# Transformer layer: multi-head attention and block-quantized gated feed-forward network

A Trainium2 kernel in raw Bass, and a series of changes to it. Each change is traced through the code, then its result is given.

The kernel runs as blocks in which each of the five engines has its own instruction stream and explicit semaphores order them. `attention_block` walks 16 batches: `batch(0)`, a `Fori` loop over the middle ones, and the last ones peeled with integer indices. PE writes scores, weighted values and transposes into a ring of PSUM banks ordered by `TILES_IN_RING`, and `room` yields the waits that free a bank before its next tile. Beside the attention work, FFN weights go three slabs at a time from `slabs` through `w_raw`, are quantized by DVE, Pool and ACT, and return to `slabs_kept`. After `batch(B - 2)` SP loads the quantized weights into `splits` and `xn` for `ffn_block`.

## The inputs

The reference program's inputs, by name, type and shape:

~~~text
L0_attn_x: float32 [16, 512, 256]
L0_attn_w_att_val: float32 [16, 16, 16]
L0_attn_wv_w: float32 [256, 256]
L0_attn_wv_b: float32 [256]
L0_attn_out_w: float32 [256, 256]
L0_attn_out_b: float32 [256]
L0_ffn_w_gate: float32 [704, 256]
L0_ffn_w_up: float32 [704, 256]
L0_ffn_w_down: float32 [256, 704]
~~~

## The kernel

This version passes the check below. Parts that the changes do not touch are left out, as marked.

~~~python
import concourse.bass as bass
from concourse import mybir
from contextlib import ExitStack
F32 = mybir.dt.float32
F32R = mybir.dt.float32r
ALU = mybir.AluOpType
ACT = mybir.ActivationFunctionType
AX = mybir.AxisListType
P = 128
B, T, E = 16, 512, 256
H, D = 16, 16
I = 704
TT = T // P
TILES = B * TT
HALVES = E // P
HH = H // HALVES
QUAD = 4
QUADS = H // QUAD
PAIRS = 2
ROWS = 2
BLK = 16
VW = 32
KM = 4 * D
STORES = (4 + 2) * 16
SLABS = 2 * I // P * HALVES + HALVES * ((I + P - 1) // P)
UNIT = 3
UNITS = B - 2
FK = [(k * P, min(P, I - k * P)) for k in range((I + P - 1) // P)]
CH = I // 2
SHIFT_MIN = 2.0 ** 22 + 2
TIE_DOWN = 1.0 - 2.0 ** -22
SCALE_MIN = 1e-12
EPS = 1e-5
def spread(ap, n):
    return ap.unsqueeze(2).broadcast_to([ap.shape[0], ap.shape[1], n])
def blocks(ap):
    return ap.rearrange("p (k n) -> p k n", n=BLK)
def normalized(dve, xn_row, x_row, mean, rstd):
    return dve.tensor_scalar(xn_row.rearrange("p (a d h) -> p a d h", d=D, h=HH),
                             x_row.rearrange("p o (a h d) -> p (o a) d h", d=D, h=HH),
                             mean, rstd, ALU.subtract, ALU.mult)
def wait(eng, semaphore, count):
    if not (isinstance(count, int) and count <= 0):
        eng.wait_ge(semaphore, count)
def rounds(eng, body, first, loop, last, unroll=2):
    for n in range(first, unroll * loop[0]):
        body(n, n % 2)
    with eng.Fori(*loop) as b:
        for u in range(unroll):
            body(unroll * b + u, u % 2)
    for n in range(unroll * loop[1], last):
        body(n, n % 2)
def build(nc, x, w_att, wv_w, wv_b, out_w, out_b, w_gate, w_up, w_down, out):
    def dram(name, shape, dt):
        return nc.dram_tensor(name, shape, dt, kind="Internal").ap()
    x_rows = dram("x_rows", [B, HALVES, 4, D, HH, T], F32)
    q_rows = dram("q_rows", [B, HALVES, 2, D, HH, T], F32)
    max_rows = dram("max_rows", [B * QUADS, 2 * QUAD * TT, TT, 32], F32)
    slabs = dram("slabs", [UNITS * UNIT + 4, P, P], F32)
    slabs_kept = dram("slabs_kept", [UNITS * UNIT, P, P], F32)
    whole = ExitStack()
    with whole:
        def sb(name, shape, dt=F32, ctx=whole):
            return ctx.enter_context(nc.sbuf_tensor(name, shape, dt))
        x_all = sb("x_all", [P, TILES, E])
        ident = sb("ident", [P, P])
        xn = sb("xn", [P, TT, E])
        splits = sb("splits", [P, 4, HALVES, T], F32R)
# ... lines 69 to 76 left out
        sems = {n: whole.enter_context(nc.semaphore(n)) for n in
# ... lines 78 to 96 left out
def ffn_weights(xn, splits):
    flat = splits[:, :, :, :].rearrange("p k a t -> p (k a t)").bitcast(F32)
    n = HALVES * 2 * I
    full = I // P
    down = [flat[:, n + k * E:n + (k + 1) * E] for k in range(full)] + [xn[:, k, :] for k in range(len(FK) - full)]
    return flat[:, 0:n].rearrange("p (a c) -> p a c", a=HALVES), down
def row_tile(tile, m):
    return tile[KM * m:KM * m + KM, :, :]
def load_stacks(sp, b, g, x_stack, q_stack, x_rows, q_rows, stored, stack_loaded):
    a, h0 = g * QUAD // HH, g * QUAD % HH
    sp.wait_ge(stored[a], STORES * (b + 1))
    for m in range(ROWS):
        h = h0 + PAIRS * m
        src = x_rows[bass.ds(b, 1), a, :, :, h:h + PAIRS, :]
        sp.dma_start(row_tile(x_stack[g], m).bitcast(F32),
                     src.rearrange("o k d h t -> (o k d) h t")).then_inc(stack_loaded[g], 16)
        src = q_rows[bass.ds(b, 1), a, :, :, h:h + PAIRS, :]
        for k in range(2):
            sp.dma_start(row_tile(q_stack[g], m)[2 * D * k:2 * D * k + 2 * D, :, :].bitcast(F32),
                         src.rearrange("o k d h t -> (o k d) h t")).then_inc(stack_loaded[g], 16)
def first_block(nc, ctx, x, w_att, wv_w, wv_b, out_w, out_b,
                xn, splits, v_dense, stats, mean_var, rstd, minus_half, eps, ident, x_all, out_T, out_bias,
                x_rows, q_rows, sems, qw_cols, vw_T, v_bias, q_stack, x_stack):
    def sb(name, shape, dt=F32):
        return ctx.enter_context(nc.sbuf_tensor(name, shape, dt))
    def pb(name, shape):
        return ctx.enter_context(nc.psum_tensor(name, shape, F32))
    def sem(name):
        return ctx.enter_context(nc.semaphore(name))
# ... lines 126 to 147 left out
    TURNS = [([vw_dh[:, n, a * P:(a + 1) * P] for a in range(HALVES) for n in range(HALVES)],
# ... lines 149 to 151 left out
    with nc.Block() as block:
        @block.sync
        def _(sp):
            def load_x(at, n, loaded):
                sp.dma_start(x_all[:, at * TT:(at + n) * TT, :],
                             x[at:at + n].rearrange("b (s p) e -> p (b s) e", p=P)).then_inc(loaded, 16)
            def store(a, dst, rows):
                for k, t in enumerate(rows):
                    sp.dma_start(dst[0:1, a, k].rearrange("o d h t -> (o d h) t"), t[:, a, :].bitcast(F32))\
                      .then_inc(stored[a], 16)
# ... lines 162 to 197 left out
        def _(act):
# ... lines 199 to 217 left out
            for a in range(HALVES):
                act.wait_ge(q_made, a + 1)
                act.activation(qh[:, a, :], q_bank[a][:, :], ACT.Copy, scale=D ** -0.5).then_inc(qh_done, 1)
            move(1)
        @block.tensor
# ... lines 223 to 249 left out
        def _(dve):
            def statistics(d):
                wait(dve, mv_done, TT * d)
                for s in range(TT):
                    dve.bn_stats(stats[:, s, :], x_all[:, d * TT + s:d * TT + s + 1, :]).then_inc(bn_done, 1)
            def aggregate(d):
                dve.wait_ge(bn_done, TT * (d + 1))
                wait(dve, xn_done, TT * d)
                for s in range(TT):
                    dve.bn_aggr(mean_var[:, s, :], stats[:, s, :]).then_inc(mv_done, 1)
# ... lines 260 to 266 left out
            def low_x(a):
                dve.wait_ge(xh_done, a + 1)
                dve.wait_ge(x_copied, a + 1)
                dve.tensor_tensor(xl[:, a, :], raw[:, a, :], xh[:, a, :].bitcast(F32), ALU.subtract)\
                   .then_inc(xl_done, 1)
# ... lines 272 to 297 left out
def attention_block(nc, ctx, x, max_rows, w_gate, w_up, w_down, slabs, slabs_kept,
# ... lines 299 to 301 left out
    def sb(name, shape, dt=F32):
        return ctx.enter_context(nc.sbuf_tensor(name, shape, dt))
    def pb(name, shape):
        return ctx.enter_context(nc.psum_tensor(name, shape, F32))
    def sem(name):
        return ctx.enter_context(nc.semaphore(name))
# ... lines 308 to 335 left out
    STACK = ROWS * 3 * 16
# ... lines 337 to 343 left out
    misc_ready, kept_used, sum_used, recip_done = (
        sem(n) for n in ("misc_ready", "kept_used", "sum_used", "recip_done"))
    w_copied, w_loaded, w_stored = sem("w_copied"), sem("w_loaded"), sem("w_stored")
    w_peak, w_scaled, w_inverted, w_tied, w_in_units, w_magnified, w_shifted, w_unshifted, w_quantized = (
        sem(n) for n in ("w_peak", "w_scaled", "w_inverted", "w_tied", "w_in_units", "w_magnified",
                         "w_shifted", "w_unshifted", "w_quantized"))
    LAST = B * QUADS - 1
    IN_STEP = {(0, 1): ("x0", "rows3"), (0, 3): ("q0", "x1", "turn0"), (1, 1): ("weights", "rows0"), (1, 3): ("v0", "turn1"),
               (2, 1): ("q1", "rows1"), (2, 3): ("proj0",), (3, 1): ("v1",), (3, 3): ("proj1", "rows2")}
    ALL = [kind for kinds in IN_STEP.values() for kind in kinds]
    PREPARE = ("x0", "q0", "x1", "q1", "v0", "v1")
    FINISH = ("rows3", "turn0", "turn1", "proj0", "proj1")
    BY_ACT = [kind for kind in ALL if kind[0] in "xqw" or kind[:4] == "turn"]
    BY_DVE = [kind for kind in ALL if kind not in BY_ACT]
    TILES_IN_RING = []
    for g in range(QUADS):
        for j in range(TT):
            TILES_IN_RING += [("max", g, QUAD * j + k) for k in range(QUAD)]
            if j % 2 == 0:
                TILES_IN_RING.append(("pv", g, j // 2))
            else:
                TILES_IN_RING += IN_STEP[g, j]
    TILES_IN_RING += [None] * (-len(TILES_IN_RING) % len(ring))
    AT = {tile: n for n, tile in enumerate(TILES_IN_RING) if tile}
    def bank(tile):
        return ring[AT[tile] % len(ring)]
    def stands(kind, b):
        if not isinstance(b, int):
            return True
        if b < 0 or b > B:
            return False
        return {0: kind not in FINISH and kind != "weights", B - 1: kind not in PREPARE and kind != "weights",
                B: kind in FINISH}.get(b, True)
    def use(kind, b, kinds=ALL):
        order = [k for k in kinds if stands(k, b)]
        if isinstance(b, int):
            before = sum(stands(k, n) for n in range(b) for k in kinds)
        else:
            before = len(kinds) * b - sum(not stands(k, 0) for k in kinds)
        return before + order.index(kind)
    def uses_before(b, kinds):
        if isinstance(b, int):
            return sum(stands(k, n) for n in range(b) for k in kinds)
        return len(kinds) * b - sum(not stands(k, 0) for k in kinds)
# ... lines 388 to 405 left out
    def room(tiles, b):
        counts, sample = {}, {}
        for tile in tiles:
            n, c, probe = AT[tile], b, b if isinstance(b, int) else 2
            while True:
                n -= len(ring)
                if n < 0:
                    n, c, probe = n + len(TILES_IN_RING), c - 1, probe - 1
                if isinstance(b, int) and c < -1:
                    break
                if in_ring(TILES_IN_RING[n], c):
                    semaphore, count = emptied(TILES_IN_RING[n], c)
                    size = emptied(TILES_IN_RING[n], probe)[1]
                    if semaphore not in counts or size > sample[semaphore]:
                        counts[semaphore], sample[semaphore] = count, size
                    break
        return list(counts.items())
    def prepared(c):
        return not isinstance(c, int) or c < B
    def quantizing(b):
        return not isinstance(b, int) or b < UNITS
    STATS = [(1, 0), (1, 1), (1, 2), (2, 0)]
    AGGREGATE = (2, 1)
    WEIGHTS = {(1, 0): "peak", (1, 1): "scale", (1, 2): "invert", (2, 0): "shift", (2, 1): "unshift"}
    POOL_STEP = {(0, 0): ("maxima", "values0", "halves", "x0"), (0, 1): ("values1",), (0, 3): ("values2",),
                 (1, 0): ("maxima", "q0", "values3"), (1, 1): ("halves", "x1"),
                 (1, 2): ("tie", "units"), (2, 0): ("maxima",),
                 (2, 1): ("halves",), (2, 2): ("deviation", "quantized"), (2, 3): ("q1",), (3, 0): ("maxima", "normal0"),
                 (3, 1): ("halves", "normal1"), (3, 2): ("normal2",), (3, 3): ("normal3",)}
    ZEROED = 2
    POOL_SET = ZEROED + 3 + ROWS + 2 * QUADS
    COPIES = 14
    def head_of(place):
        return 2 * (place % ROWS) + place // ROWS
    with nc.Block() as block:
        @block.gpsimd
        def _(pool):
            def fill(n, at, value):
                wait(pool, pool_set, n)
                pool.memset(at, value).then_inc(pool_set, 1)
                return n + 1
            def set_up():
                n = 0
                for u in range(2):
                    n = fill(n, max_stack[u][:, :, :].bitcast(F32), 0.0)
                n = fill(n, one[:, :], 1.0)
                n = fill(n, tie_down[:, :], TIE_DOWN)
                n = fill(n, max_ones[:, :, :].bitcast(F32), 0.0)
                for m in range(ROWS):
                    n = fill(n, max_ones[KM * m:KM * m + 2, :, :].bitcast(F32), 1.0)
                for k in range(QUADS):
                    n = fill(n, v[k][:, :, :, D:VW], 0.0)
                for k in range(QUADS):
                    n = fill(n, v[k][:, :, :, D:D + 1], 1.0)
                return n
            def deviation(d):
                pool.wait_ge(mv_done, TT * (d + 1))
                wait(pool, xn_done, TT * d)
# ... lines 464 to 466 left out
            def split_maxima(i, g, start):
                u, n = g % 2, QUAD * TT
                pool.wait_ge(m_used, n * (i + 1))
                if not start:
                    pool.wait_ge(m_turned, i - 1)
                pool.tensor_tensor(max_cols[u][:, 0:n].bitcast(F32R), neg_max[u][:, :],
                                   one[:, :].broadcast_to([P, n]), ALU.mult).then_inc(m_split, 1)
                pool.wait_ge(m_split, i + 1)
                pool.tensor_tensor(max_cols[u][:, n:2 * n].bitcast(F32R), neg_max[u][:, :],
                                   max_cols[u][:, 0:n], ALU.subtract).then_inc(m_low, 1)
            def ready_values(b, g, first):
# ... lines 478 to 483 left out
                at = x_all[:, bass.ds(i, 1), :].rearrange("p o e -> p (o e)")
                pool.tensor_tensor(at, at, out_bias[:, :], ALU.add).then_inc(bias_added, 1)
                pool.tensor_copy(v[g][:, :, :, 0:D], v_dense[:, :, g * QUAD * D:(g + 1) * QUAD * D]
                                 .rearrange("p s (h d) -> p s h d", d=D)).then_inc(v_spread, 1)
            def add_halves(i, g):
                pool.wait_ge(pv_begun, i + 1)
                pool.wait_ge(pv_ended, i + 1)
                pool.tensor_tensor(pv_rows[g % 2][:, :], pv_more[:, :], pv_rows[g % 2][:, :], ALU.add)\
                    .then_inc(pv_summed, 1)
            def split(kind, b):
# ... lines 494 to 498 left out
                pool.wait_ge(stored[a], STORES * (b + 1))
                pool.tensor_tensor(high[:, a, :], at[:, :], one[:, :].broadcast_to([P, T]), ALU.mult).then_inc(high_done, 1)
                pool.wait_ge(high_done, HALVES * (b + 1) + a + 1)
                pool.tensor_tensor(low[:, a, :], at[:, :], high[:, a, :].bitcast(F32), ALU.subtract)\
                    .then_inc(low_done, 1)
            def normalize(d, s):
                if s == 0:
                    pool.wait_ge(rstd_done, d + 1)
                    pool.wait_ge(misc_ready, use("x1", d - 2) + 1)
                else:
                    pool.wait_ge(xn_done, TT * d + s)
# ... lines 510 to 516 left out
            def weights(task, b):
                if task == "tie":
                    pool.wait_ge(w_peak, b + 1)
                    pool.tensor_tensor(w_raw[:, :], w_raw[:, :], tie_down[:, :].broadcast_to([P, UNIT * P]), ALU.mult).then_inc(w_tied, 1)
                elif task == "units":
                    pool.wait_ge(w_tied, b + 1)
# ... lines 523 to 525 left out
                else:
                    pool.wait_ge(w_unshifted, b + 1)
                    pool.tensor_tensor(blocks(w_level[:, :]), blocks(w_units[:, :]), spread(w_scale[:, :], BLK),
                                       ALU.mult).then_inc(w_quantized, 1)
            def batch(b):
                first = isinstance(b, int) and b == 0
                last = isinstance(b, int) and b == B - 1
                for g in range(QUADS):
                    for j in range(TT):
                        for task in POOL_STEP.get((g, j), ()):
                            if task == "maxima":
                                if not (last and g == 3):
                                    split_maxima(QUADS * b + g + 1, (g + 1) % QUADS, first and g == 0)
                            elif task[:6] == "values":
                                ready_values(b, int(task[6]), first)
                            elif task == "halves":
                                if not (first and g == 0):
                                    add_halves(QUADS * b + g - 1, (g - 1) % QUADS)
                            elif task in ("tie", "units", "quantized"):
                                if quantizing(b):
                                    weights(task, b)
                            elif task == "deviation":
                                if prepared(b + 2):
                                    deviation(b + 2)
                            elif task[:6] == "normal":
                                if prepared(b + 2):
                                    normalize(b + 2, int(task[6]))
                            elif prepared(b + 1):
                                split(task, b)
            pool.memset(w_turned[:, :], 0.0).then_inc(w_stored, 16)
            pool.wait_ge(pool_set, set_up())
            split_maxima(0, 0, True)
            batch(0)
            with pool.Fori(1, B - 2) as b:
                batch(b)
            batch(B - 2)
            batch(B - 1)
            add_halves(LAST, QUADS - 1)
        @block.sync
        def _(sp):
            def store(c, a, dst, name, rows):
                sp.wait_ge(x_low if name[0] == "x" else q_low, HALVES * (c - 1) + a + 1)
                for k, t in enumerate(rows):
                    sp.dma_start(dst[bass.ds(c, 1), a, k].rearrange("o d h t -> (o d h) t"),
                                 t[:, a, :].bitcast(F32)).then_inc(stored[a], 16)
            def store_half(c, a):
                store(c, a, x_rows, f"x{a}", (xh, xl, xl, xh))
                store(c, a, q_rows, f"q{a}", (qh, ql))
            def batch(b):
                last = isinstance(b, int) and b == B - 1
                for g in range(QUADS):
                    i = QUADS * b + g
                    if not last:
                        if g % 2 == 0:
                            store_half(b + 1, g // 2)
                        sp.wait_ge(s_ready, QUAD * TT * (i + 1))
                        load_stacks(sp, b + 1, g, x_stack, q_stack, x_rows, q_rows, stored, stack_loaded)
                        if g == 3 and quantizing(b + 1):
                            sp.wait_ge(w_quantized, b + 1)
                            load_weights(b + 1)
                        if g == 1 and stands("weights", b):
                            store_weights(b)
            def load_weights(b):
                sp.dma_start(w_raw[:, :].rearrange("p (s c) -> p s c", c=P),
                             slabs[bass.ds(UNIT * b, UNIT)].rearrange("s p c -> p s c")).then_inc(w_loaded, 16)
            def store_weights(b):
                sp.wait_ge(kept_used, use("weights", b, BY_ACT) + 1)
                sp.dma_start(slabs_kept[bass.ds(UNIT * (b - 1), UNIT)].rearrange("s p c -> p s c"),
                             w_turned[:, :].rearrange("p (s c) -> p s c", c=P)).then_inc(w_stored, 16)
            for g in range(2, QUADS):
                load_stacks(sp, 0, g, x_stack, q_stack, x_rows, q_rows, stored, stack_loaded)
            sp.wait_ge(w_copied, 16 * COPIES)
            load_weights(0)
            batch(0)
            with sp.Fori(1, B - 2) as b:
                batch(b)
            batch(B - 2)
            sp.wait_ge(sum_used, use("v1", B - 2, BY_DVE) + 1)
            gate_up_T, down_T = ffn_weights(xn, splits)
            sp.wait_ge(w_stored, 16 * (1 + UNITS))
            sp.wait_ge(w_loaded, 16 * (UNITS + 1))
            gate_up_kept = slabs_kept[0:2 * I // P * HALVES].rearrange("(r a) p c -> a p r c", a=HALVES)
            for a in range(HALVES):
                sp.dma_start(gate_up_T[:, a, :].rearrange("p (r c) -> p r c", c=P), gate_up_kept[a])\
                  .then_inc(ffn_loaded, 16)
            down_kept = slabs_kept[2 * I // P * HALVES:SLABS].rearrange("(n k) p c -> k p n c", n=HALVES)
            for k, (_, width) in enumerate(FK):
                sp.dma_start(down_T[k][0:width, :].rearrange("p (n c) -> p n c", c=P), down_kept[k, 0:width])\
                  .then_inc(ffn_loaded, 16)
            batch(B - 1)
            sp.wait_ge(ffn_loaded, 16 * (HALVES + len(FK)))
        @block.tensor
        def _(pe):
            def max_scores(b, g, n):
                c, q = b + (g + 2) // QUADS, (g + 2) % QUADS
                p, s = divmod(n, TT)
                tiles = [("max", g, ROWS * n + m) for m in range(ROWS)]
                if n == 0:
                    pe.wait_ge(stack_loaded[q], STACK * (c + 1))
                for semaphore, count in room(tiles, b):
                    pe.wait_ge(semaphore, count)
                for m in range(ROWS):
                    pe.matmul(bank(tiles[m])[:, :], row_tile(q_stack[q], m)[:, p, s * P:(s + 1) * P],
                              row_tile(x_stack[q], m)[:, p, :], start=True, stop=True).then_inc(m_ready, 1)
# ... lines 630 to 638 left out
            def weigh_values(b, g, second):
                i, q = (QUADS * b + g - 1, (g - 1) % QUADS) if second else (QUADS * b + g, g)
                tile = ("pv", g, 0 if second else 1)
                steps = (2, 3) if second else (0, 1)
                for semaphore, count in room([tile], b):
                    pe.wait_ge(semaphore, count)
                if not second:
                    pe.wait_ge(v_spread, i + 1)
                for j in steps:
                    pe.wait_ge(p_ready, QUAD * (TT * i + j + 1))
                    for k in range(QUAD):
                        h = head_of(k)
                        m = pe.matmul(bank(tile)[VW * h:VW * h + VW, :], v[q][:, j, h, :], probs[j][:, k, :],
                                      start=(j == steps[0]), stop=(j == steps[1]))
                m.then_inc(pv_done, 1)
            def prepare(kind, c):
# ... lines 655 to 662 left out
                else:
                    pe.wait_ge(kept_used, use("x1", c - 1, BY_ACT) + 1)
                    for half in range(2):
                        s = 2 * a + half
# ... lines 667 to 699 left out
            def other(kind, b):
                for semaphore, count in room([kind], b):
                    pe.wait_ge(semaphore, count)
                if kind == "weights":
                    turn_weights(b)
                elif kind in PREPARE:
                    prepare(kind, b + 1)
                else:
                    finish(kind, b)
            def quad(b, g, first, last):
                i = QUADS * b + g
                start = first and g == 0
                ahead = not (last and g >= 2)
                for j in range(TT):
                    if ahead:
                        max_scores(b, g, PAIRS * j)
                    if j == 0:
                        pe.wait_ge(max_loaded[g], 16 * ROWS * (b + 1))
                    for p in range(PAIRS):
                        key_scores(i, g, j, p, start)
                    if ahead:
                        max_scores(b, g, PAIRS * j + 1)
                    if j == 0 and not start:
                        weigh_values(b, g, True)
                    if j == 2:
                        weigh_values(b, g, False)
                    for kind in IN_STEP.get((g, j), ()):
                        if stands(kind, b):
                            other(kind, b)
            def batch(b):
                for g in range(QUADS):
                    quad(b, g, isinstance(b, int) and b == 0, isinstance(b, int) and b == B - 1)
            for g in range(2):
                for n in range(PAIRS * TT):
                    max_scores(-1, g + 2, n)
            pe.wait_ge(pool_set, POOL_SET)
            batch(0)
            with pe.Fori(1, B - 2) as b:
                batch(b)
            batch(B - 2)
            batch(B - 1)
            weigh_values(B, 0, True)
            for kind in [kind for kind in ALL if kind in FINISH]:
                other(kind, B)
        @block.scalar
        def _(act):
            def exponentials(i, j, start):
                for k in range(QUAD):
                    act.wait_ge(s_ready, QUAD * (TT * i + j) + k + 1)
# ... lines 749 to 751 left out
            def end_half(i, g):
                act.wait_ge(pv_done, 2 * i + 2)
                wait(act, pv_summed, i)
                act.activation(pv_more[:, :], bank(("pv", (g + 1) % QUADS, 0))[:, :], ACT.Copy).then_inc(pv_ended, 1)
            def begin_half(i, g):
                act.wait_ge(pv_done, 2 * i + 1)
                act.activation(pv_rows[g % 2][:, :], bank(("pv", g, 1))[:, :], ACT.Copy).then_inc(pv_begun, 1)
            def turn(kind, b):
                act.wait_ge(misc_ready, use(kind, b) + 1)
                act.activation(o_T[int(kind[4])][:, :], bank(kind)[:, :], ACT.Copy).then_inc(kept_used, 1)
            def keep_weights(b):
                act.wait_ge(misc_ready, use("weights", b) + 1)
                act.wait_ge(w_stored, 16 * b)
                act.activation(w_turned[:, :], bank("weights")[:, 0:UNIT * P], ACT.Copy).then_inc(kept_used, 1)
            def weight_magnitude(b):
                act.wait_ge(w_in_units, b + 1)
                act.activation(w_level[:, :], w_units[:, :], ACT.Abs, scale=2.0 ** 22).then_inc(w_magnified, 1)
            def keep(kind, c):
                a = int(kind[1])
                act.wait_ge(misc_ready, use(kind, c - 1) + 1)
                if kind[0] == "x":
                    wait(act, x_low, HALVES * (c - 2) + a + 1)
                    act.activation(raw_x[a][:, :], bank(kind)[:, :], ACT.Copy).then_inc(kept_used, 1)
                else:
                    wait(act, q_low, HALVES * (c - 1) + a)
                    act.activation(raw_q[:, :], bank(kind)[:, :], ACT.Copy, scale=D ** -0.5).then_inc(kept_used, 1)
            def quad(b, g, first, last):
                i = QUADS * b + g
                for j in range(TT):
                    exponentials(i, j, first and g == 0)
                    if j == 0 and not (first and g == 0):
                        end_half(i - 1, (g - 1) % QUADS)
                    if j == 2:
                        begin_half(i, g)
                    for kind in IN_STEP.get((g, j), ()):
                        if stands(kind, b) and kind[:4] == "turn":
                            turn(kind, b)
                        if stands(kind, b) and kind[0] in "xq":
                            keep(kind, b + 1)
                        if stands(kind, b) and kind == "weights":
                            keep_weights(b)
                    if (g, j) == (1, 3) and quantizing(b):
                        weight_magnitude(b)
                    if j == 0 and not (last and g == 3):
                        store_maxima(i + 1, (g + 1) % QUADS)
                    if j == 1 and not (last and g == 3):
                        load_maxima(i + 1, (g + 1) % QUADS)
            def store_maxima(i, g):
                act.wait_ge(m_turned, i + 1)
                act.dma_start(max_rows[bass.ds(i, 1)].rearrange("o c r t -> (o r) c t"), max_turned[g % 2][:, :])\
                   .then_inc(max_stored, 16)
            def load_maxima(i, g):
                act.wait_ge(max_stored, 16 * (i + 1))
                if isinstance(i, int) and i < 2:
                    act.wait_ge(pool_set, ZEROED)
                rows = max_rows[bass.ds(i, 1)].rearrange("o (l h s) r t -> (o l) h (s r t)", l=2, h=QUAD)
                for m in range(ROWS):
                    act.dma_start(max_stack[g % 2][KM * m:KM * m + 2, :, :].bitcast(F32),
                                  rows[:, PAIRS * m:PAIRS * m + PAIRS, :]).then_inc(max_loaded[g], 16)
            def load_x(c):
                act.dma_start(x_all[:, bass.ds(TT * c, TT), :],
                             x[bass.ds(c, 1)].rearrange("o (s p) e -> p (o s) e", p=P)).then_inc(x_loaded, 16)
            def batch(b):
                if prepared(b + 2):
                    load_x(b + 2)
                for g in range(QUADS):
                    quad(b, g, isinstance(b, int) and b == 0, isinstance(b, int) and b == B - 1)
            def copy_weights():
                full, rest = I // P, I % P
                tiles = 2 * I // P
                gate_up = slabs[0:HALVES * tiles].rearrange("(r a) p c -> a p r c", a=HALVES)
                down = slabs[HALVES * tiles:SLABS].rearrange("(n k) p c -> n p k c", n=HALVES)
                filler = slabs[SLABS:].rearrange("(r a) p c -> a p r c", a=HALVES)
                for a in range(HALVES):
                    cols = slice(a * P, (a + 1) * P)
                    act.dma_start(gate_up[a][:, 0:full, :], w_gate[0:full * P, cols].rearrange("(r p) c -> p r c", p=P))\
                       .then_inc(w_copied, 16)
                    act.dma_start(gate_up[a][:, full + 1:tiles, :],
                                  w_up[P - rest:I, cols].rearrange("(r p) c -> p r c", p=P)).then_inc(w_copied, 16)
                act.dma_start(slabs[HALVES * full:HALVES * full + HALVES, 0:rest].rearrange("a p c -> p a c"),
                              w_gate[full * P:I, :].rearrange("p (a c) -> p a c", c=P)).then_inc(w_copied, 16)
                act.dma_start(slabs[HALVES * full:HALVES * full + HALVES, rest:P].rearrange("a p c -> p a c"),
                              w_up[0:P - rest, :].rearrange("p (a c) -> p a c", c=P)).then_inc(w_copied, 16)
                for n in range(HALVES):
                    act.dma_start(down[n][:, 0:full, :],
                                  w_down[n * P:(n + 1) * P, 0:full * P].rearrange("p (k c) -> p k c", c=P))\
                       .then_inc(w_copied, 16)
                last = down[:, :, full, :].rearrange("n p c -> p n c")
                part = w_down[:, full * P:I].rearrange("(n p) c -> p n c", p=P)
                act.dma_start(last[:, :, 0:rest], part).then_inc(w_copied, 16)
                act.dma_start(last[:, :, rest:P], part[:, :, 0:P - rest]).then_inc(w_copied, 16)
                for at, src, n in ((0, w_gate, full), (full, w_up, 1)):
                    for a in range(HALVES):
                        act.dma_start(filler[a][:, at:at + n],
                                      src[0:n * P, a * P:(a + 1) * P].rearrange("(r p) c -> p r c", p=P))                           .then_inc(w_copied, 16)
            copy_weights()
            store_maxima(0, 0)
            load_maxima(0, 0)
            batch(0)
            with act.Fori(1, B - 2) as b:
                batch(b)
            batch(B - 2)
            batch(B - 1)
            end_half(LAST, QUADS - 1)
            turn("turn0", B)
            turn("turn1", B)
        @block.vector
        def _(dve):
            def reduce_max(i, g, k):
                n, m = divmod(k, ROWS)
                p, s = divmod(n, TT)
                at = TT * (PAIRS * m + p) + s
                tile = bank(("max", (g - 2) % QUADS, k))
                dve.wait_ge(m_ready, QUAD * TT * i + k + 1)
                dve.tensor_reduce(neg_max[g % 2][:, at:at + 1], tile[:, :],
                                  AX.X, ALU.max, negate=True).then_inc(m_used, 1)
            def turn_maxima(i, g, start):
                dve.wait_ge(m_low, i + 1)
                if not start:
                    dve.wait_ge(max_stored, 16 * (i - 1))
                dve.transpose(max_turned[g % 2][:, :], max_cols[g % 2][:, :]).then_inc(m_turned, 1)
            def statistics(d, tiles):
                wait(dve, mv_done, TT * d)
                dve.wait_ge(x_loaded, 16 * (d - 1))
                for s in tiles:
                    dve.bn_stats(stats[:, s, :], x_all[:, bass.ds(d * TT + s, 1), :]).then_inc(bn_done, 1)
            def aggregate_waits(d):
                dve.wait_ge(bn_done, TT * (d + 1))
                wait(dve, xn_done, TT * d)
            def aggregate():
                for s in range(TT):
                    dve.bn_aggr(mean_var[:, s, :], stats[:, s, :]).then_inc(mv_done, 1)
            def weights(task, b):
                if task == "peak":
                    dve.wait_ge(w_loaded, 16 * (b + 1))
                    dve.tensor_reduce(w_scale[:, :], blocks(w_raw[:, :]), AX.X, ALU.max, apply_absolute_value=True)\
                       .then_inc(w_peak, 1)
# ... lines 889 to 923 left out
            def other(kind, b):
                if kind[0] == "v":
                    keep_values(kind, b + 1)
                elif kind[:4] == "rows":
                    weigh_rows(kind, b)
                elif kind[:4] == "proj":
                    add_residual(kind, b)
            def quad(b, g, first, last):
                i = QUADS * b + g
                ahead = not (last and g >= 2)
                turning = not (last and g == 3)
                norm = prepared(b + 2)
                for j in range(TT):
                    for s in range(TT):
                        if s == 2 and norm and (g, j) == AGGREGATE:
                            aggregate_waits(b + 2)
                        if ahead:
                            reduce_max(i + 2, (g + 2) % QUADS, TT * j + s)
                        if s == 2 and quantizing(b) and (g, j) in WEIGHTS:
                            weights(WEIGHTS[g, j], b)
                        if j == 0 and s == 3 and turning:
                            turn_maxima(i + 1, (g + 1) % QUADS, first and g == 0)
                        if s == 2 and norm and (g, j) == AGGREGATE:
                            aggregate()
                    for kind in IN_STEP.get((g, j), ()):
                        if stands(kind, b):
                            other(kind, b)
                    if norm and (g, j) in STATS:
                        statistics(b + 2, (STATS.index((g, j)),))
            def batch(b):
                for g in range(QUADS):
                    quad(b, g, isinstance(b, int) and b == 0, isinstance(b, int) and b == B - 1)
            for g in range(2):
                for k in range(QUAD * TT):
                    reduce_max(g, g, k)
                if g == 0:
                    turn_maxima(g, g, True)
            batch(0)
            with dve.Fori(1, B - 2) as b:
                batch(b)
            batch(B - 2)
            batch(B - 1)
            for kind in ("rows3", "proj0", "proj1"):
                other(kind, B)
def ffn_block(nc, ctx, x_all, ident, minus_half, eps, gate_up_T, down_T, out):
    def sb(name, shape, dt=F32):
        return ctx.enter_context(nc.sbuf_tensor(name, shape, dt))
    def pb(name, shape):
        return ctx.enter_context(nc.psum_tensor(name, shape, F32))
    def sem(name):
        return ctx.enter_context(nc.semaphore(name))
    def pair(name, shape, dt=F32):
        return [sb(f"{name}{u}", shape, dt) for u in range(2)]
# ... lines 977 to 995 left out
    MOVES = 3
    S = 6
    ROUNDS = (-4, (1, TILES // 4 - 1), TILES + 2, 4)
    def exists(n):
        return not isinstance(n, int) or 0 <= n < TILES
    with nc.Block() as block:
        @block.gpsimd
        def _(pool):
            def deviation(n, u):
                pool.wait_ge(f_mv, n + 1)
                wait(pool, f_xn, n - 1)
# ... lines 1007 to 1009 left out
                pool.tensor_tensor(rstd[u][:, :], rstd[u][:, :], minus_half[:, 0:1], ALU.pow)\
                    .then_inc(f_rstd, 1)
            def scale_back(n, level, scale, out, step, freed, freed_by, done):
                pool.wait_ge(step, S * (n + 1))
                wait(pool, freed, freed_by)
                pool.tensor_tensor(blocks(out), blocks(level), spread(scale, BLK), ALU.mult).then_inc(done, 1)
            def body(n, u):
                if exists(n + 4):
# ... lines 1018 to 1026 left out
        def _(dve):
            def amax(n, src, scale, step, freed):
                wait(dve, freed, n - 1)
                dve.tensor_reduce(scale, blocks(src), AX.X, ALU.max, apply_absolute_value=True)\
                   .then_inc(step, 1)
            def scale_of(n, scale, step):
                dve.wait_ge(step, S * n + 1)
                dve.tensor_scalar(scale, scale, 1.0 / 6.0, SCALE_MIN, ALU.mult, ALU.max).then_inc(step, 1)
            def invert(n, scale, inverse, step):
                dve.wait_ge(step, S * n + 2)
                dve.reciprocal(inverse, scale).then_inc(step, 1)
            def in_units(n, src, inverse, units, step):
                dve.wait_ge(step, S * n + 3)
                dve.scalar_tensor_tensor(out=blocks(units), in0=blocks(src), scalar=TIE_DOWN,
                                         in1=spread(inverse, BLK), op0=ALU.mult, op1=ALU.mult)\
                   .then_inc(step, 1)
            def shift(n, mag, units, level, step, mag_done):
                dve.wait_ge(mag_done, n + 1)
                dve.scalar_tensor_tensor(out=level, in0=mag, scalar=SHIFT_MIN, in1=units,
                                         op0=ALU.max, op1=ALU.subtract).then_inc(step, 1)
            def unshift(n, mag, level, step):
                dve.wait_ge(step, S * n + 5)
                dve.scalar_tensor_tensor(out=level, in0=mag, scalar=SHIFT_MIN, in1=level,
                                         op0=ALU.max, op1=ALU.subtract).then_inc(step, 1)
            def body(n, u):
# ... lines 1052 to 1089 left out
                if exists(n - 2):
                    dve.wait_ge(y_made, n - 1)
                    at = x_all[:, bass.ds(n - 2, 1), :].rearrange("p o e -> p (o e)")
                    dve.tensor_tensor(at, y_bank[:, :], at, ALU.add).then_inc(y_added, 1)
                if has_h:
                    shift(n, hs[3], hs[2], hs[4], h_step, h_mag_done)
# ... lines 1096 to 1109 left out
        def _(act):
            def magnitude(n, units, mag, step, done):
                act.wait_ge(step, S * n + 4)
                act.activation(mag, units, ACT.Abs, scale=2.0 ** 22).then_inc(done, 1)
            def body(n, u):
                if exists(n - 1):
# ... lines 1116 to 1191 left out
_INS = ['L0_attn_x', 'L0_attn_w_att_val', 'L0_attn_wv_w', 'L0_attn_wv_b', 'L0_attn_out_w', 'L0_attn_out_b',
        'L0_ffn_w_gate', 'L0_ffn_w_up', 'L0_ffn_w_down']
_OUTS = [((16, 512, 256), 'float32')]
def kernel(**inputs):
# ... lines 1196 to 1201 left out
    for name in _INS:
        a = _np.ascontiguousarray(inputs[name])
        arrays[f"in_{name}_dram"] = a
        args.append(nc.dram_tensor(f"in_{name}_dram", a.shape, _mybir.dt.from_np(a.dtype), kind="ExternalInput").ap())
    for i, (shape, dtype) in enumerate(_OUTS):
        dt = _mybir.dt.from_np(_np.dtype(dtype))
        args.append(nc.dram_tensor(f"out_{i}_dram", shape, dt, kind="ExternalOutput").ap())
# ... lines 1209 to 1213 left out
~~~

## The check

Each version is built for the chip and then run in the instruction-level simulator with its race detector on. The run must end, and the outputs must be finite and agree with the reference within bounds. A version can fail by a data race (a PSUM bank conflict among them), a semaphore race, a deadlock, NaN or inf, wrong values, a read of memory that it has not written, or a refusal by the build. The simulator fills memory that was never written with NaN and refuses most reads of bytes that still belong to an earlier tile.

## Change 1, to the kernel above

~~~diff
--- before.py
+++ after.py
@@ -603,7 +603,7 @@
             sp.wait_ge(sum_used, use("v1", B - 2, BY_DVE) + 1)
             gate_up_T, down_T = ffn_weights(xn, splits)
             sp.wait_ge(w_stored, 16 * (1 + UNITS))
-            sp.wait_ge(w_loaded, 16 * (UNITS + 1))
+            sp.wait_ge(w_loaded, 16 * UNITS)
             gate_up_kept = slabs_kept[0:2 * I // P * HALVES].rearrange("(r a) p c -> a p r c", a=HALVES)
             for a in range(HALVES):
                 sp.dma_start(gate_up_T[:, a, :].rearrange("p (r c) -> p r c", c=P), gate_up_kept[a])\
~~~

The sync engine's wait on `w_loaded` before it loads the FFN weights is lowered from `16 * (UNITS + 1)` to `16 * UNITS`. Two things are to be checked: whether every `load_weights` transfer into `w_raw` is known to have landed before those bytes are used again, and whether `w_loaded` can reach the new count only when the transfers it stands for are complete.

`load_weights(0)` comes first, `batch(0)` issues unit 1, and `sp.Fori(1, B - 2)` issues units 2 to 14, since `quantizing(b + 1)` is true for a loop variable: 15 transfers. Readers stop at unit 13, because `quantizing(14)` is false. Unit 14 lands unread, but reuse of `w_raw` after the block matters. The two `gate_up_T` loads follow it on SP's queue; these three transfers lead with 128 partitions on both sides and use 16 engines each. The Trainium skill, "DMA: Bandwidth & Descriptors", has each engine's semaphore write land after all its earlier writes. SP's closing wait for `ffn_loaded`, 128 from eight loads, therefore covers unit 14.

`load_weights(b + 1)` follows `sp.wait_ge(w_quantized, b + 1)`. Pool raises that count after its `tie` awaited `w_peak`, which DVE raises after `dve.wait_ge(w_loaded, 16 * (b + 1))`. One transfer is in flight at a time, and unit 14 is issued with `w_loaded` already at 224. So 16 * 14 = 224 means units 0 to 13 in full.

Verdict: it passes the check.

Result: the version passed the check.

## Change 2, on top of change 1

~~~diff
--- before.py
+++ after.py
@@ -56,7 +56,7 @@
     x_rows = dram("x_rows", [B, HALVES, 4, D, HH, T], F32)
     q_rows = dram("q_rows", [B, HALVES, 2, D, HH, T], F32)
     max_rows = dram("max_rows", [B * QUADS, 2 * QUAD * TT, TT, 32], F32)
-    slabs = dram("slabs", [UNITS * UNIT + 4, P, P], F32)
+    slabs = dram("slabs", [UNITS * UNIT, P, P], F32)
     slabs_kept = dram("slabs_kept", [UNITS * UNIT, P, P], F32)
     whole = ExitStack()
     with whole:
@@ -424,17 +424,16 @@
         return not isinstance(c, int) or c < B
     def quantizing(b):
         return not isinstance(b, int) or b < UNITS
-    STATS = [(1, 0), (1, 1), (1, 2), (2, 0)]
-    AGGREGATE = (2, 1)
-    WEIGHTS = {(1, 0): "peak", (1, 1): "scale", (1, 2): "invert", (2, 0): "shift", (2, 1): "unshift"}
-    POOL_STEP = {(0, 0): ("maxima", "values0", "halves", "x0"), (0, 1): ("values1",), (0, 3): ("values2",),
-                 (1, 0): ("maxima", "q0", "values3"), (1, 1): ("halves", "x1"),
-                 (1, 2): ("tie", "units"), (2, 0): ("maxima",),
-                 (2, 1): ("halves",), (2, 2): ("deviation", "quantized"), (2, 3): ("q1",), (3, 0): ("maxima", "normal0"),
-                 (3, 1): ("halves", "normal1"), (3, 2): ("normal2",), (3, 3): ("normal3",)}
+    STATS = {(0, 2): (0, 1), (0, 3): (2, 3)}
+    AGGREGATE = (1, 2)
+    WEIGHTS = {(1, 3): "peak", (2, 0): "scale", (2, 1): "invert", (3, 0): "shift", (3, 1): "unshift"}
+    POOL_STEP = {(0, 0): ("maxima", "values0", "halves", "x0"), (0, 1): ("values1",), (0, 3): ("values2", "values3"),
+                 (1, 0): ("maxima", "q0"), (1, 1): ("halves", "x1"), (1, 3): ("deviation",), (2, 0): ("maxima", "normal0"),
+                 (2, 1): ("halves", "normal1"), (2, 2): ("tie", "units"), (2, 3): ("q1", "normal2"),
+                 (3, 0): ("maxima",), (3, 1): ("halves", "normal3"), (3, 2): ("quantized",)}
     ZEROED = 2
     POOL_SET = ZEROED + 3 + ROWS + 2 * QUADS
-    COPIES = 14
+    COPIES = 12
     def head_of(place):
         return 2 * (place % ROWS) + place // ROWS
     with nc.Block() as block:
@@ -556,8 +555,9 @@
             pool.wait_ge(pool_set, set_up())
             split_maxima(0, 0, True)
             batch(0)
-            with pool.Fori(1, B - 2) as b:
+            with pool.Fori(1, B - 3) as b:
                 batch(b)
+            batch(B - 3)
             batch(B - 2)
             batch(B - 1)
             add_halves(LAST, QUADS - 1)
@@ -597,8 +597,9 @@
             sp.wait_ge(w_copied, 16 * COPIES)
             load_weights(0)
             batch(0)
-            with sp.Fori(1, B - 2) as b:
+            with sp.Fori(1, B - 3) as b:
                 batch(b)
+            batch(B - 3)
             batch(B - 2)
             sp.wait_ge(sum_used, use("v1", B - 2, BY_DVE) + 1)
             gate_up_T, down_T = ffn_weights(xn, splits)
@@ -734,8 +735,9 @@
                     max_scores(-1, g + 2, n)
             pe.wait_ge(pool_set, POOL_SET)
             batch(0)
-            with pe.Fori(1, B - 2) as b:
+            with pe.Fori(1, B - 3) as b:
                 batch(b)
+            batch(B - 3)
             batch(B - 2)
             batch(B - 1)
             weigh_values(B, 0, True)
@@ -790,8 +792,11 @@
                             keep(kind, b + 1)
                         if stands(kind, b) and kind == "weights":
                             keep_weights(b)
-                    if (g, j) == (1, 3) and quantizing(b):
+                    if (g, j) == (2, 3) and quantizing(b):
                         weight_magnitude(b)
+                    if (g, j) == (1, 0) and prepared(b + 3):
+                        act.wait_ge(bn_done, TT * (b + 3))
+                        load_x(b + 3)
                     if j == 0 and not (last and g == 3):
                         store_maxima(i + 1, (g + 1) % QUADS)
                     if j == 1 and not (last and g == 3):
@@ -812,8 +817,6 @@
                 act.dma_start(x_all[:, bass.ds(TT * c, TT), :],
                              x[bass.ds(c, 1)].rearrange("o (s p) e -> p (o s) e", p=P)).then_inc(x_loaded, 16)
             def batch(b):
-                if prepared(b + 2):
-                    load_x(b + 2)
                 for g in range(QUADS):
                     quad(b, g, isinstance(b, int) and b == 0, isinstance(b, int) and b == B - 1)
             def copy_weights():
@@ -840,16 +843,18 @@
                 part = w_down[:, full * P:I].rearrange("(n p) c -> p n c", p=P)
                 act.dma_start(last[:, :, 0:rest], part).then_inc(w_copied, 16)
                 act.dma_start(last[:, :, rest:P], part[:, :, 0:P - rest]).then_inc(w_copied, 16)
-                for at, src, n in ((0, w_gate, full), (full, w_up, 1)):
-                    for a in range(HALVES):
-                        act.dma_start(filler[a][:, at:at + n],
-                                      src[0:n * P, a * P:(a + 1) * P].rearrange("(r p) c -> p r c", p=P))                           .then_inc(w_copied, 16)
+                for a in range(HALVES):
+                    n = (UNITS * UNIT - SLABS) // HALVES
+                    act.dma_start(filler[a], w_gate[0:n * P, a * P:(a + 1) * P].rearrange("(r p) c -> p r c", p=P))\
+                       .then_inc(w_copied, 16)
+            load_x(2)
             copy_weights()
             store_maxima(0, 0)
             load_maxima(0, 0)
             batch(0)
-            with act.Fori(1, B - 2) as b:
+            with act.Fori(1, B - 3) as b:
                 batch(b)
+            batch(B - 3)
             batch(B - 2)
             batch(B - 1)
             end_half(LAST, QUADS - 1)
@@ -949,7 +954,7 @@
                         if stands(kind, b):
                             other(kind, b)
                     if norm and (g, j) in STATS:
-                        statistics(b + 2, (STATS.index((g, j)),))
+                        statistics(b + 2, STATS[g, j])
             def batch(b):
                 for g in range(QUADS):
                     quad(b, g, isinstance(b, int) and b == 0, isinstance(b, int) and b == B - 1)
@@ -959,8 +964,9 @@
                 if g == 0:
                     turn_maxima(g, g, True)
             batch(0)
-            with dve.Fori(1, B - 2) as b:
+            with dve.Fori(1, B - 3) as b:
                 batch(b)
+            batch(B - 3)
             batch(B - 2)
             batch(B - 1)
             for kind in ("rows3", "proj0", "proj1"):
~~~

The change shrinks `slabs`, peels batch `B - 3` from each loop, issues `load_x` earlier, and moves the normalization and weight steps. Two things are to be checked: whether each `load_weights` and `load_x` stays within `slabs` and `x` and matches the counts awaited on `w_loaded` and `x_loaded`, and whether the moved steps rewrite `xn`, `v` and `w_level` only after their last readers.

With `Fori(1, B - 3)` the loop variable ends at 12. SP loads units 0, 1 and 2 to 13; `quantizing(14)` is false in `batch(13)`. That is 14 loads, 16 * `UNITS` = 224, ending at slab 42 of 42, all filled by the 12 copies that `COPIES` counts. ACT issues `load_x(2)`, `load_x(3)`, then 4 to 15; `prepared(16)` is false. `load_x(d)` is number d - 1, which `statistics` awaits as `16 * (d - 1)`, and `act.wait_ge(bn_done, TT * (b + 3))` keeps one in flight. Bounds and counts agree.

`normal0` still awaits `misc_ready` for `x1` of batch b before rewriting `xn`. In batch 0 `v[3]` has no earlier reader; from batch 1 on, `values3` at (0, 3) follows Pool's `halves` at (0, 0), which awaits `pv_ended` 4b; ACT raises that after `pv_done` 8b, the second half of quad 4b - 1, last reader of `v[3]`. `weight_magnitude` rewrites `w_level` at ACT's (2, 3), after `keep_weights` at (1, 1) awaited the previous unit's turn in `misc_ready`. Each rewrite stays behind its last reader.

Verdict: it passes the check.

Result: the version passed the check.

## Change 3, on top of change 2

~~~diff
--- before.py
+++ after.py
@@ -56,7 +56,7 @@
     x_rows = dram("x_rows", [B, HALVES, 4, D, HH, T], F32)
     q_rows = dram("q_rows", [B, HALVES, 2, D, HH, T], F32)
     max_rows = dram("max_rows", [B * QUADS, 2 * QUAD * TT, TT, 32], F32)
-    slabs = dram("slabs", [UNITS * UNIT, P, P], F32)
+    slabs = dram("slabs", [UNITS * UNIT + 4, P, P], F32)
     slabs_kept = dram("slabs_kept", [UNITS * UNIT, P, P], F32)
     whole = ExitStack()
     with whole:
@@ -355,15 +355,18 @@
     FINISH = ("rows3", "turn0", "turn1", "proj0", "proj1")
     BY_ACT = [kind for kind in ALL if kind[0] in "xqw" or kind[:4] == "turn"]
     BY_DVE = [kind for kind in ALL if kind not in BY_ACT]
+    IDLE_AFTER = (0, 2)
     TILES_IN_RING = []
     for g in range(QUADS):
         for j in range(TT):
             TILES_IN_RING += [("max", g, QUAD * j + k) for k in range(QUAD)]
             if j % 2 == 0:
                 TILES_IN_RING.append(("pv", g, j // 2))
+                if (g, j) == IDLE_AFTER:
+                    TILES_IN_RING.append(None)
             else:
                 TILES_IN_RING += IN_STEP[g, j]
-    TILES_IN_RING += [None] * (-len(TILES_IN_RING) % len(ring))
+    assert len(TILES_IN_RING) % len(ring) == 0
     AT = {tile: n for n, tile in enumerate(TILES_IN_RING) if tile}
     def bank(tile):
         return ring[AT[tile] % len(ring)]
@@ -433,7 +436,7 @@
                  (3, 0): ("maxima",), (3, 1): ("halves", "normal3"), (3, 2): ("quantized",)}
     ZEROED = 2
     POOL_SET = ZEROED + 3 + ROWS + 2 * QUADS
-    COPIES = 12
+    COPIES = 14
     def head_of(place):
         return 2 * (place % ROWS) + place // ROWS
     with nc.Block() as block:
@@ -604,7 +607,7 @@
             sp.wait_ge(sum_used, use("v1", B - 2, BY_DVE) + 1)
             gate_up_T, down_T = ffn_weights(xn, splits)
             sp.wait_ge(w_stored, 16 * (1 + UNITS))
-            sp.wait_ge(w_loaded, 16 * UNITS)
+            sp.wait_ge(w_loaded, 16 * (UNITS + 1))
             gate_up_kept = slabs_kept[0:2 * I // P * HALVES].rearrange("(r a) p c -> a p r c", a=HALVES)
             for a in range(HALVES):
                 sp.dma_start(gate_up_T[:, a, :].rearrange("p (r c) -> p r c", c=P), gate_up_kept[a])\
@@ -843,10 +846,10 @@
                 part = w_down[:, full * P:I].rearrange("(n p) c -> p n c", p=P)
                 act.dma_start(last[:, :, 0:rest], part).then_inc(w_copied, 16)
                 act.dma_start(last[:, :, rest:P], part[:, :, 0:P - rest]).then_inc(w_copied, 16)
-                for a in range(HALVES):
-                    n = (UNITS * UNIT - SLABS) // HALVES
-                    act.dma_start(filler[a], w_gate[0:n * P, a * P:(a + 1) * P].rearrange("(r p) c -> p r c", p=P))\
-                       .then_inc(w_copied, 16)
+                for at, src, n in ((0, w_gate, full), (full, w_up, 1)):
+                    for a in range(HALVES):
+                        act.dma_start(filler[a][:, at:at + n],
+                                      src[0:n * P, a * P:(a + 1) * P].rearrange("(r p) c -> p r c", p=P))                           .then_inc(w_copied, 16)
             load_x(2)
             copy_weights()
             store_maxima(0, 0)
~~~

The change places a `None` inside `TILES_IN_RING`, enlarges `slabs` with its filler copies, and raises the `w_loaded` wait to `16 * (UNITS + 1)`. Two things are to be checked: whether `room` frees each ring bank before its next tile is written, and whether the `load_weights` calls issued before that wait bring `w_loaded` to the awaited count.

`TILES_IN_RING` holds 64 `max` tiles, 8 `pv` tiles, 15 tiles of `IN_STEP` and one `None`, 88 entries. `AT` is built from that list, and both `bank` and `room` take their positions from `AT`, so the waits move with the shift. PE issues tiles in list order. Nothing there touches SP's weight counts.

`slabs` has 46 slabs, filled by 4 + 2 + 2 + 2 + 4 = 14 copies, as `COPIES` says, so `w_copied` is satisfied. `w_loaded` is raised only by `load_weights`, 16 per call. SP calls it for unit 0, in `batch(0)` for unit 1, and in `sp.Fori(1, B - 3)`, b = 1 to 12, for units 2 to 13. `batch(13)` and `batch(14)` have integer indices, and `quantizing(14)` and `quantizing(15)` are false. That is 14 calls, or 224.

`sp.wait_ge(w_loaded, 16 * (UNITS + 1))` asks for 240. Only SP could issue a fifteenth transfer, and SP stands at this wait; even the `batch(B - 1)` behind it loads nothing. The `gate_up_T` and `down_T` loads are never issued, and the program cannot end.

Verdict: it deadlocks.

Result: the version deadlocked.

~~~text
DeadlockException: Deadlock detected!
simulate(): machine quiescent with 5 timeline(s) still parked — deadlock:
  The program has branches, so an instruction said to be still to come may never run.
  Core 0: SP is stuck at I-1209 (DMACopy, kernel.py:613): w_loaded (Sem163) is 224 and must be >= 240. Everything found on this core that adds to it has run; SP I-1103 (DMACopy, kernel.py:592) is the last in program order.
  Core 0: ACT is stuck at I-6239 (EventSemaphore, just before kernel.py:1122): barrier_Pool_Activation_PE_DVE_SP_release (Sem97) is 0 and must be >= 1. PL I-6248 (EventSemaphore, just before kernel.py:1016) would add 4, but comes 1 instruction after I-6247, where PL is stuck; 1 more instruction would add to it.
[cut]
~~~
